# A change to a kernel

A Trainium2 kernel in raw Bass. Each change is traced through the code before it is run; then its result is given, and at the end why.

## The inputs

From the reference program:

~~~python
kernel_name = 'mk_gnn_resnorm_d2_gnn_r32_0d35b0'
~~~

The reference program's inputs, by name, type and shape:

~~~text
x: float32 [3125, 128]
src: int32 [100000]
dst: int32 [100000]
edge_type_4: int32 [100000]
L0_gnn_Wq: float32 [128, 128]
L0_gnn_bq: float32 [128]
L0_gnn_Wk: float32 [128, 128]
L0_gnn_bk: float32 [128]
L0_gnn_Wv: float32 [128, 128]
L0_gnn_bv: float32 [128]
L0_gnn_Wo: float32 [128, 128]
L0_gnn_bo: float32 [128]
L1_gnn_W_msg: float32 [512, 128]
L1_gnn_b_msg: float32 [512]
L1_gnn_w_ih: float32 [384, 128]
L1_gnn_w_hh: float32 [384, 128]
L1_gnn_b_ih: float32 [384]
L1_gnn_b_hh: float32 [384]
~~~

## The kernel

This version passes the check below. Parts that the changes do not touch are left out, as marked.

~~~python
import concourse.bass as bass
from concourse import mybir
from contextlib import ExitStack
def gnn_program(nc, x, src, dst, etype, Wq, bq, Wk, bk, Wv, bv, Wo, bo, W_msg, b_msg,
                w_ih, w_hh, b_ih, b_hh, out):
    f32, bf16, i32 = mybir.dt.float32, mybir.dt.bfloat16, mybir.dt.int32
    f16, f8, u8 = mybir.dt.float16, mybir.dt.float8e4, mybir.dt.uint8
    ALU = mybir.AluOpType
    ACT = mybir.ActivationFunctionType
    AX = mybir.AxisListType.X
    P = 128
    NODES, D = x.shape
    EDGES = src.shape[0]
    HEADS = 8
    DK = D // HEADS
    TYPES = W_msg.shape[0] // D
    STEPS = 4
    EPS = 1e-5
    BIG = 1.0e30
    BLOCKS = (NODES + P - 1) // P
    PADN = BLOCKS * P
    TAILN = NODES - (BLOCKS - 1) * P
    FULLT = EDGES // P
    TAILE = EDGES - FULLT * P
    TILES = FULLT + (TAILE > 0)
    GRP, GROUPS = 4, 4
    TURN = GRP * GROUPS
    TURNS = (TILES + BLOCKS - 1 + TURN - 1) // TURN
    VISITS = TURNS * TURN
    VROWS = (VISITS + P - 1) // P
    VPAD = VROWS * P
    NO_NODE = 1 << 20
    CHUNKS = P // HEADS
    VPC = VISITS // CHUNKS
    SEQ = VPC * P
    assert CHUNKS * VPC == VISITS
    BANK = 512
    ACC_BANKS = (PADN + BANK - 1) // BANK
    WIN = 4
    PAIRS = BLOCKS * TYPES
    WCOLS = PAIRS * WIN
    WINDOWS = (NODES + WIN - 1) // WIN
    WPB = P // WIN
    WGRP = 8
    WVISITS = TURNS * GROUPS * WGRP
    assert WVISITS >= TILES + WINDOWS
    WROWS = (WVISITS + P - 1) // P
    WPAD = WROWS * P
    WK = (WINDOWS + P - 1) // P
    WSLOTS = 4
    COUNT_OFF = WSLOTS * BANK
    EXACT = 16
    EXACT_CODE = 0x58
    LO = 2048.0
    CH = [(c * BANK, min(BANK, PADN - c * BANK)) for c in range(ACC_BANKS)]
    ctx = ExitStack()
    with ctx:
        def sb(name, shape, dt):
            return ctx.enter_context(nc.sbuf_tensor(name, shape, dt))
        def sem(name):
            return ctx.enter_context(nc.semaphore(name))
        class Chain:
            def __init__(self, eng, name):
                self.eng, self.sem, self.base, self.n = eng, sem(name), 0, 0
            def turn(self, turn, per_turn):
                self.base, self.n = turn * per_turn, 0
            def link(self, instruction):
                self.n += 1
                instruction.then_inc(self.sem, 1)
                self.eng.wait_ge(self.sem, self.base + self.n)
        kv_d = nc.dram_tensor("kv_rows", [PADN, 2 * D], f32, kind="Internal").ap()
        msg_d = nc.dram_tensor("msg_rows", [PADN * TYPES, D], f32, kind="Internal").ap()
        v_d = nc.dram_tensor("v_of_visits", [P, VISITS, D], f32, kind="Internal").ap()
        edges_d = nc.dram_tensor("edge_tiles", [VPAD, 3 * P], i32, kind="Internal").ap()
        edges_v = edges_d.rearrange("t (k e) -> t k e", k=3)
        BLK_I = PAIRS * P // 4
        counts_d = nc.dram_tensor("counts", [BLOCKS * P, BLK_I], i32, kind="Internal").ap()
        PS = ctx.enter_context(nc.psum_tensor("PS", [P, 8 * BANK], f32))
        def bank(k, n=BANK):
            return PS[:, k * BANK:k * BANK + n]
        ident = sb("ident", [P, P], f32)
        identb = sb("identb", [P, P], bf16)
        iota_row = sb("iota_row", [P, P], f32)
        iota_col = sb("iota_col", [P, 1], f32)
        visit_col = sb("visit_col", [P, VROWS], f32)
        visit_i = sb("visit_i", [P, VROWS], i32)
        ones = sb("ones", [P, P], f32)
        zerob = sb("zerob", [P, BANK], bf16)
        pad_rows = sb("pad_rows", [P, 3 * P], i32)
        last_dst = sb("last_dst", [P, VROWS], i32)
# ... lines 91 to 107 left out
        count_sb = sb("count_sb", [P, PAIRS], f32)
        bmsg_t = sb("bmsg_t", [TYPES, D], f32)
        codes = sb("codes", [P, STEPS * ACC_BANKS], f32)
        code_max = sb("code_max", [P, 1], f32)
        flag_f = sb("flag_f", [1, 1], f32)
        flag_i = sb("flag_i", [1, 1], i32)
        rel = sb("rel", [P, VPAD], f32)
        key = sb("key", [P, VPC + VPAD + VPC], f32)
        src_i = sb("src_i", [P, VPAD], i32)
        pair_i = sb("pair_i", [P, VPAD], i32)
# ... lines 118 to 129 left out
        brz = sb("brz", [P, 2], f32)
# ... lines 131 to 141 left out
        cut_at = [0]
        def cut(n):
            cut_at[0] += n
            assert cut_at[0] <= 4 * (SEQ + 2 * P)
            return region[:, cut_at[0] - n:cut_at[0]]
# ... lines 147 to 149 left out
        base_tables = cut_at[0]
# ... lines 151 to 155 left out
        cut_at[0] = base_tables
# ... lines 157 to 162 left out
        cut_at[0] += cut_at[0] % 2
        below_w = cut(WK * 2 * WINDOWS // 4 * 2).bitcast(bf16)[:, 0:VROWS * WINDOWS].rearrange("p (r w) -> p r w", r=VROWS)
        passed_w = scores[:, :, :].rearrange("p v h -> p (v h)").bitcast(bf16)[:, 0:WK * WPAD].rearrange("p (k v) -> p k v", k=WK)
        cut_at[0] = base_tables
        wedges = cut(WROWS * 3 * P).bitcast(i32).rearrange("p (r k e) -> p r k e", r=WROWS, k=3)
        wf = [cut(WPAD) for _ in range(4)]
        whi_i = wedges[:, :, 1, :]
        cut_at[0] = 0
        acc = cut(2 * BLK_I).bitcast(i32).rearrange("p (s c) -> p s c", s=2)
        cut_at[0] = base_tables
# ... lines 173 to 183 left out
        cut_at[0] = 0
        seq_s, seq_r, seq_a, seq_b = (cut(SEQ + 2 * P) for _ in range(4))
        cut_at[0] = 0
        x_again = cut(PADN)
        x1 = cut(PADN)
        hT = cut(PADN)
# ... lines 190 to 195 left out
        cut_at[0] = base_rings
# ... lines 197 to 200 left out
        gates = x_again[:, 0:2 * 3 * BANK].rearrange("p (s k n) -> p s k n", s=2, k=3)
# ... lines 202 to 206 left out
        sum_b = flat[:, PADN + 2 * BANK:PADN + 6 * BANK].rearrange("p (s n) -> p s n", s=4)
        s_w, s_x, s_b, s_pad, s_iota = sem("weights_in"), sem("x_in"), sem("bias_in"), sem("pad_rows_set"), sem("iota_done")
        s_edges, s_last = sem("edge_tiles_written"), sem("last_dst_in")
        s_const, s_xpad = sem("constants_set"), sem("x_padding_zeroed")
        s_wt, s_wc = sem("weights_transposed"), sem("weights_copied")
        s_xt, s_xc = sem("x_transposed"), sem("xT_copied")
        s_qkv, s_qkvc, s_kvd = sem("qkv_ready"), sem("qkv_copied"), sem("kv_rows_written")
        s_wvis, s_wfree, s_evac = sem("window_visit_done"), sem("window_onehots_built"), sem("window_counts_copied")
        s_flush = [sem(f"counts_written{k}") for k in range(2)]
        s_we, s_wff, s_wft, s_wrow = sem("window_edges_in"), sem("window_fields_ready"), sem("window_fields_transposed"), sem("window_rows_ready")
        s_wcp = sem("window_copied")
        s_ctz, s_cnt, s_ctt = sem("count_banks_zeroed"), sem("edge_counts_copied"), sem("edge_counts_transposed")
        s_ctc, s_hn, s_hh, s_hd, s_hl = sem("countT_copied"), sem("h_natural"), sem("h_high_ready"), sem("h_rest_ready"), sem("h_low_ready")
        s_cin = [sem(f"counts_loaded{k}") for k in range(4)]
        s_dense, s_chk, s_shi, s_sb = sem("block_product_done"), sem("codes_checked"), sem("high_sum_copied"), sem("block_sum_ready")
        s_r, s_rTc, s_g1, s_g2 = sem("message_sums_ready"), sem("rT_copied"), sem("gate_products_ready"), sem("i_n_product_ready")
        s_sr, s_sz, s_np, s_tn, s_hu = sem("r_gate_ready"), sem("z_gate_ready"), sem("candidate_input_ready"), sem("candidate_ready"), sem("state_updated")
        s_cm, s_cmr, s_flag, s_hfin = sem("code_max_ready"), sem("code_row_ready"), sem("flag_ready"), sem("last_h_product")
        s_fht, s_fhtc = sem("fallback_x1_transposed"), sem("fallback_hT_copied")
        s_below, s_left, s_passed, s_blk = sem("below_ready"), sem("tiles_before_ready"), sem("passed_ready"), sem("visit_blocks_ready")
        s_tile, s_ve, s_vf, s_vt = sem("visit_tiles_ready"), sem("visit_edges_in"), sem("visit_fields_ready"), sem("fields_transposed")
        s_vfree, s_vi, s_off = sem("field_bank_free"), sem("visit_arrays_ready"), sem("visit_offsets_ready")
        s_g = [sem(f"kv_gathered{g}") for g in range(GROUPS)]
        s_stage, s_gfree = sem("indices_staged"), sem("kv_group_scored")
        s_vsp = [sem(f"v_spilled{g}") for g in range(GROUPS)]
        s_oh, s_oht, s_ohtc, s_qe, s_pr = sem("onehot_built"), sem("onehot_transposed"), sem("onehotT_copied"), sem("q_of_edges_ready"), sem("q_bank_read")
        s_keyx, s_scx = sem("keys_spread"), sem("scores_spread")
        s_keyT, s_keyTc, s_scT, s_scTc = sem("key_transposed"), sem("keyT_copied"), sem("score_transposed"), sem("scoreT_copied")
        s_cr, s_crc, s_cc = sem("carry_rows_ready"), sem("carry_row_set"), sem("carry_column_ready")
        s_cols, s_sub, s_exp = sem("carry_inputs_set"), sem("score_less_max"), sem("exp_done")
        s_alpha, s_alT, s_alc = sem("alpha_ready"), sem("alpha_transposed"), sem("alpha_copied")
        s_vin = [sem(f"v_loaded{g}") for g in range(GROUPS)]
        s_av, s_sum = sem("weighted_v_ready"), sem("att_group_summed")
        s_zero = sem("sum_banks_zeroed")
        s_attc, s_o, s_x2, s_res = sem("att_copied"), sem("o_product_ready"), sem("x_again_in"), sem("residual_ready")
        s_lnv, s_lnr, s_lnc, s_sq = sem("ln_centred"), sem("ln_root"), sem("ln_varsum"), sem("ln_squared")
        s_x1, s_ht, s_htc = sem("x1_ready"), sem("x1_transposed"), sem("hT_copied")
        s_m, s_mc = sem("messages_ready"), sem("messages_copied")
# ... lines 245 to 253 left out
        NW = len(weights)
# ... lines 255 to 257 left out
        W_BATCHES = [(k, min(4, NW - k)) for k in range(0, NW, 4)]
        X_BATCHES = [(k, min(4, BLOCKS - k)) for k in range(0, BLOCKS, 4)]
        G_BATCHES = [(k, min(4, VPC - k)) for k in range(0, VPC, 4)]
        FIELD_PARTS = [(0, 4), (4, VROWS - 4)]
        biases = ([(bqkv_b[:, k * D:(k + 1) * D], b) for k, b in enumerate((bq, bk, bv))]
                  + [(bo_b[:, :], bo), (bmsg_b[:, :], b_msg)])
        def flag_value(eng):
            return eng.value_load(flag_i[0:1, 0:1], min_val=0, max_val=1)
        def psT(g):
            return bank(5).bitcast(bf16)[:, (g % 2) * BANK:(g % 2 + 1) * BANK]
        @block.sync
        def _(sp):
            sp.wait_ge(s_pad, 2)
            for k, a in enumerate((src, dst, etype)):
                sp.dma_start(edges_v[0:FULLT, k, :], a[0:FULLT * P].rearrange("(t e) -> t e", e=P)).then_inc(s_edges, 16)
                sp.dma_start(edges_v[FULLT:TILES, k, 0:TAILE], a[FULLT * P:EDGES].rearrange("(t e) -> t e", t=1)).then_inc(s_edges, 16)
                sp.dma_start(edges_v[FULLT:TILES, k, TAILE:P], pad_rows[0:1, k * P + TAILE:(k + 1) * P]).then_inc(s_edges, 16)
# ... lines 275 to 285 left out
                with nc.allow_non_contiguous_dma(reason="a few hundred bias elements"):
                    sp.dma_start(to[:, :], b.rearrange("(k p) -> p k", p=P)).then_inc(s_b, 16)
            sp.wait_ge(s_edges, 16 * 10)
            with nc.allow_non_contiguous_dma(reason="one element of each tile"):
                sp.dma_start(last_dst[:, :], edges_d.rearrange("(r p) c -> p r c", p=P)[:, :, 2 * P - 1:2 * P].rearrange("p r c -> p (r c)")).then_inc(s_last, 16)
            sp.dma_start(bmsg_t[:, :], b_msg.rearrange("(t f) -> t f", t=TYPES)).then_inc(s_b, 16)
            for n, (b0, nb) in enumerate(X_BATCHES):
                sp.wait_ge(s_qkvc, b0 + nb)
                sp.dma_start(kv_d[b0 * P:(b0 + nb) * P, :].rearrange("(b p) c -> p b c", p=P),
                             kv_st[:, b0 * 2 * D:(b0 + nb) * 2 * D].rearrange("p (b c) -> p b c", b=nb)).then_inc(s_kvd, 16)
# ... lines 296 to 340 left out
        @block.gpsimd
        def _(pool):
            ch = Chain(pool, "pool_chain")
            ch.link(nc.gpsimd.memset(pad_rows[:, :], 0))
            nc.gpsimd.memset(pad_rows[:, P:2 * P], NO_NODE).then_inc(s_pad, 2)
            nc.gpsimd.iota(ints, [[1, WPAD]], base=0, channel_multiplier=0).then_inc(s_iota, 1)
            nc.gpsimd.iota(wtile_i[:, :], [[P, WROWS]], base=0, channel_multiplier=1).then_inc(s_iota, 1)
            nc.gpsimd.iota(visit_i[:, :], [[P, VROWS]], base=0, channel_multiplier=1).then_inc(s_iota, 1)
            pool.wait_ge(s_edges, 16 * 10)
            pool.wait_ge(s_tile, 1)
            for r in range(WROWS):
                nc.gpsimd.indirect_dma_start(
                    out=wedges[:, r, :, :].rearrange("p k e -> p (k e)"), out_offset=None, in_=edges_d[:, :],
                    in_offset=bass.IndirectOffsetOnAxis(ap=wtile_i[:, r:r + 1], axis=0)).then_inc(s_we, 16)
            pool.wait_ge(s_wft, 2)
            for r in range(VROWS):
                nc.gpsimd.indirect_dma_start(
                    out=visit_edges[:, r, :, :].rearrange("p k e -> p (k e)"), out_offset=None, in_=edges_d[:, :],
                    in_offset=bass.IndirectOffsetOnAxis(ap=tile_i[:, r:r + 1], axis=0)).then_inc(s_ve, 16)
            pool.wait_ge(s_kvd, 16 * len(X_BATCHES))
            pool.wait_ge(s_vt, 2)
            with pool.Fori(0, TURNS) as i:
                for g in range(GROUPS):
                    pool.wait_ge(s_gfree, i * GROUPS + g + 1)
                    pool.wait_ge(s_vsp[g], 16 * (i + 1))
                    pool.wait_ge(s_stage, i * GROUPS + g + 1)
                    pool.nop(nofuse=True)
                    for j in range(GRP):
                        nc.gpsimd.indirect_dma_start(
                            out=kv_g[:, g, j, :], out_offset=None, in_=kv_d[:, :],
                            in_offset=bass.IndirectOffsetOnAxis(ap=stage[:, g, j:j + 1], axis=0)).then_inc(s_g[g], 16)
            pool.wait_ge(s_flag, 1)
            with pool.If(flag_value(pool) > 0):
                with pool.Fori(0, STEPS) as s:
                    for k in range(4):
                        pool.wait_ge(s_md[k], 16 * len(range(k, BLOCKS, 4)) * (s + 1) + 16)
                    pool.nop(nofuse=True)
                    with pool.Fori(0, TURNS) as i:
                        for g in range(GROUPS):
                            pool.wait_ge(s_msum, (s * TURNS + i) * GROUPS + g + 1)
                            pool.wait_ge(s_mstage, (s * TURNS + i) * GROUPS + g + 1)
                            pool.nop(nofuse=True)
                            for j in range(GRP):
                                nc.gpsimd.indirect_dma_start(
                                    out=g_ring[:, g, j, :], out_offset=None, in_=msg_d[:, :],
                                    in_offset=bass.IndirectOffsetOnAxis(ap=stage[:, g, j:j + 1], axis=0)).then_inc(s_mg[g], 16)
        @block.scalar
        def _(act):
            ch = Chain(act, "act_chain")
            for n, (k0, nk) in enumerate(W_BATCHES):
                act.wait_ge(s_wt, n + 1)
                for k in range(k0, k0 + nk):
                    last = nc.scalar.copy(wT[k], bank(n % 2)[:, (k - k0) * D:(k - k0 + 1) * D])
                last.then_inc(s_wc, 1)
            for n, (b0, nb) in enumerate(X_BATCHES):
                act.wait_ge(s_xt, n + 1)
# ... lines 397 to 403 left out
            def copy_windows(first, windows, slot):
                _, left = nc.values_load_multi_w_load_instructions(
                    wleave_row[0:1, bass.ds(first, windows)], engines=(mybir.EngineType.Activation,), min_val=1, max_val=WPAD + WGRP)
                to = acc[:, slot, :].bitcast(f8).rearrange("p (j n) -> p j n", j=PAIRS)
                for w in range(windows):
                    act.wait_ge(s_wvis, left[w])
                    act.nop(nofuse=True)
                    nc.scalar.copy(to[:, :, w * WIN:(w + 1) * WIN],
                                   bank(w % WSLOTS, WCOLS).rearrange("p (j n) -> p j n", j=PAIRS), saturate=False).then_inc(s_wcp, 1)
                    act.wait_ge(s_wcp, first + w + 1)
                    nc.scalar.copy(bank(w % WSLOTS, WCOLS), zerob[:, 0:WCOLS]).then_inc(s_evac, 1)
# ... lines 415 to 450 left out
            def layernorm_root(turn):
                act.wait_ge(s_lnv, turn)
                nc.scalar.activation(hT[:, :], x1[:, :] if turn == 1 else x_again[:, :], ACT.Square).then_inc(s_sq, 1)
                act.wait_ge(s_lnc, turn)
                nc.scalar.activation(ln_var[:, :], ln_sum[:, :], ACT.Sqrt, bias=eps_col[:, :], scale=1.0 / D).then_inc(s_lnr, 1)
# ... lines 456 to 462 left out
            LB = len(X_BATCHES)
            with act.Fori(0, STEPS) as s:
# ... lines 465 to 469 left out
                def chunk(c, blocks):
                    n = blocks * P
                    t = s * ACC_BANKS + c
                    for k in range(blocks):
                        act.wait_ge(s_dense, s * BLOCKS + c * 4 + k + 5)
                        nc.scalar.copy(s_hi[:, k % 2, :], bank(2 * (k % 2))).then_inc(s_shi, 1)
                    act.wait_ge(s_r, t + 1)
                    nc.scalar.copy(rT[:, 0, 0:n], bank(4, n)).then_inc(s_rTc, 1)
                    act.wait_ge(s_g1, t + 1)
                    nc.scalar.activation(gates[:, 0, 0, 0:n], bank(5, n), ACT.Sigmoid, bias=brz[:, 0:1]).then_inc(s_sr, 1)
                    nc.scalar.activation(gates[:, 0, 1, 0:n], bank(6, n), ACT.Sigmoid, bias=brz[:, 1:2]).then_inc(s_sz, 1)
                    act.wait_ge(s_np, t + 1)
                    nc.scalar.activation(gates[:, 0, 2, 0:n], gates[:, 0, 2, 0:n], ACT.Tanh, bias=bih[:, 2:3]).then_inc(s_tn, 1)
                with act.Fori(0, ACC_BANKS - 1) as c:
                    chunk(c, 4)
                chunk(ACC_BANKS - 1, BLOCKS - 4 * (ACC_BANKS - 1))
            act.wait_ge(s_flag, 1)
            with act.If(flag_value(act) > 0):
                for n, (b0, nb) in enumerate(X_BATCHES):
                    act.wait_ge(s_fht, n + 1)
                    nc.scalar.copy(hT[:, b0 * P:(b0 + nb) * P], bank(n % 2)[:, 0:nb * P]).then_inc(s_fhtc, 1)
                for g in range(GROUPS):
                    nc.scalar.copy(stage[:, g, :], pair_i[:, g * GRP:(g + 1) * GRP]).then_inc(s_mstage, 1)
                with act.Fori(0, STEPS) as s:
                    with act.Fori(0, TURNS) as i:
# ... lines 495 to 511 left out
        def _(dve):
            ch = Chain(dve, "dve_chain")
            link = ch.link
            V = nc.vector
# ... lines 516 to 531 left out
            link(V.tensor_scalar(limit_w, iota_w[:, 0:WINDOWS], float(WIN), float(WIN), ALU.mult, ALU.add))
            V.tensor_scalar(ident[:, :], iota_row[:, :], iota_col[:, :], None, ALU.is_equal)
            V.tensor_scalar(identb[:, :], iota_row[:, :], iota_col[:, :], None, ALU.is_equal).then_inc(s_const, 1)
            dve.wait_ge(s_last, 16)
            link(V.tensor_copy(last_dstf[:, :], last_dst[:, :]))
            V.tensor_tensor(below[:, :, :], last_dstf[:, :].unsqueeze(2).to_broadcast([P, VROWS, BLOCKS - 1]),
                            limit[:, :].unsqueeze(1).to_broadcast([P, VROWS, BLOCKS - 1]), ALU.is_lt)
            V.tensor_tensor(below_w, last_dstf[:, :].unsqueeze(2).to_broadcast([P, VROWS, WINDOWS]),
                            limit_w.unsqueeze(1).to_broadcast([P, VROWS, WINDOWS]), ALU.is_lt).then_inc(s_below, 1)
            dve.wait_ge(s_left, 1)
            link(V.tensor_tensor(leave[:, :], bank(4)[0:BLOCKS - 1, 0:1], iota_col[0:BLOCKS - 1, :], ALU.add))
# ... lines 543 to 561 left out
            def pack(row, n, bits, to, extra):
                part = row.rearrange("a (q k) -> a q k", k=4)
                acc_ = row_first[0:1, 0:n // 4]
                link(V.scalar_tensor_tensor(out=acc_, in0=part[:, :, 1], scalar=float(1 << bits), in1=part[:, :, 0], op0=ALU.mult, op1=ALU.add))
                link(V.scalar_tensor_tensor(out=acc_, in0=part[:, :, 2], scalar=float(1 << 2 * bits), in1=acc_, op0=ALU.mult, op1=ALU.add))
                link(V.scalar_tensor_tensor(out=acc_, in0=part[:, :, 3], scalar=float(1 << 3 * bits), in1=acc_, op0=ALU.mult, op1=ALU.add))
                if extra is None:
                    return V.tensor_copy(to, acc_)
                return V.tensor_tensor(to, acc_, extra, ALU.add)
# ... lines 571 to 629 left out
            def build_onehot(to, v):
                return V.tensor_tensor(to, rel[:, bass.ds(v, GRP)].unsqueeze(2).to_broadcast([P, GRP, P]),
                                       iota_row[:, :].unsqueeze(1).to_broadcast([P, GRP, P]), ALU.is_equal)
# ... lines 633 to 642 left out
            with dve.Fori(0, TURNS) as i:
                lc.turn(i, 2 * GROUPS)
                for g in range(GROUPS):
# ... lines 646 to 662 left out
                    dve.nop(nofuse=True)
                    V.tensor_copy(stage[:, g, :], src_i[:, bass.ds(i * TURN + TURN + g * GRP, GRP)]).then_inc(s_stage, 1)
                    V.tensor_reduce(scores[:, bass.ds(i * TURN + g * GRP, GRP), :],
                                    p.rearrange("p (j h c) -> p j h c", j=GRP, h=HEADS), AX, ALU.add).then_inc(s_gfree, 1)
            dve.wait_ge(s_qe, GROUPS * TURNS)
            V.tensor_copy(count_sb[:, :], PS[:, COUNT_OFF:COUNT_OFF + PAIRS]).then_inc(s_cnt, 1)
            for g in range(GROUPS):
                dve.wait_ge(s_vsp[g], 16 * (TURNS + 1))
            for k in range(2):
# ... lines 672 to 691 left out
            def scan(data, to, reverse, op0, op1, initial):
                reset = seq_r[:, 1:SEQ + 1] if reverse else seq_r[:, 0:SEQ]
                data, to = data[:, 0:SEQ], to[:, 0:SEQ]
                if reverse:
                    data, to, reset = data[:, ::-1], to[:, ::-1], reset[:, ::-1]
                link(V.tensor_tensor_scan(to, reset, data, initial, op0, op1))
# ... lines 698 to 753 left out
            def layernorm(frm, centred, to, turn):
                def nodes(a):
                    return a.rearrange("p (b c) -> p b c", c=D)
                link(V.tensor_reduce(ln_sum[:, :], nodes(frm), AX, ALU.add))
                link(V.tensor_scalar(ln_sum[:, :], ln_sum[:, :], 1.0 / D, None, ALU.mult))
                V.tensor_tensor(nodes(centred), nodes(frm), ln_sum[:, :].unsqueeze(2).to_broadcast([P, BLOCKS, D]),
                                ALU.subtract).then_inc(s_lnv, 1)
                dve.wait_ge(s_sq, turn)
                V.tensor_reduce(ln_sum[:, :], nodes(hT), AX, ALU.add).then_inc(s_lnc, 1)
                dve.wait_ge(s_lnr, turn)
                link(V.reciprocal(ln_sum[:, :], ln_var[:, :]))
                return V.tensor_tensor(nodes(to), nodes(centred), ln_sum[:, :].unsqueeze(2).to_broadcast([P, BLOCKS, D]), ALU.mult)
# ... lines 766 to 768 left out
            LB = len(X_BATCHES)
# ... lines 770 to 840 left out
        def _(pe):
            T = nc.tensor
            def tr(to, frm, k=P, idn=None):
                return T.transpose(to, frm, (ident if idn is None else idn)[0:k, 0:k])
# ... lines 845 to 853 left out
            for n, (b0, nb) in enumerate(X_BATCHES):
                if n >= 2:
                    pe.wait_ge(s_xc, n - 1)
                for b in range(b0, b0 + nb):
                    last = tr(bank(2 + n % 2)[:, (b - b0) * P:(b - b0 + 1) * P], x_nat[:, b * P:(b + 1) * P])
                last.then_inc(s_xt, 1)
            pe.wait_ge(s_below, 1)
            for r in range(VROWS):
                T.matmul(bank(4)[0:BLOCKS - 1, 0:1], lhsT=below[:, r, :], rhs=ones[:, 0:1], start=(r == 0), stop=(r == VROWS - 1))
            for k in range(WK):
# ... lines 864 to 909 left out
            def load(row, at):
                _, vals = nc.values_load_multi_w_load_instructions(
                    row[0:1, bass.ds(at, 1)], engines=(mybir.EngineType.PE,), min_val=0, max_val=1 << 20)
                return vals[0]
            def block_of(word, j):
                return (word >> (5 * j)) & 31
            def node_of(word, j):
                return nc.s_assert_within(block_of(word, j) * P, 0, PADN - P, skip_runtime_bounds_check_because="the staircase ends at the last block")
# ... lines 918 to 984 left out
            def zero_sums():
                for k, (a, n) in enumerate(CH):
                    T.matmul(bank(k, n), lhsT=zerob[:, 0:P], rhs=zerob[:, 0:n], start=True, stop=True)
# ... lines 988 to 1020 left out
            LB = len(X_BATCHES)
# ... lines 1022 to 1035 left out
                    def messages(k):
                        pe.wait_ge(s_sb, s * BLOCKS + c * 4 + k + 1)
                        for ty in range(TYPES):
                            T.matmul(bank(4)[:, k * P:(k + 1) * P], lhsT=wmsgT[:, ty * D:(ty + 1) * D], rhs=sum_b[:, k, ty * P:(ty + 1) * P],
                                     start=(ty == 0), stop=False)
                        pe.nop(nofuse=True)
                        return T.matmul(bank(4)[:, k * P:(k + 1) * P], lhsT=bmsg_t[:, :], rhs=countT[:, bass.ds(c * BANK + k * P, P)],
                                        start=False, stop=True)
# ... lines 1044 to 1070 left out
            pe.wait_ge(s_cm, 1)
            tr(bank(0)[0:1, 0:P], code_max[:, :]).then_inc(s_cmr, 1)
            pe.wait_ge(s_flag, 1)
            with pe.If(flag_value(pe) > 0):
                for n, (b0, nb) in enumerate(X_BATCHES):
                    if n >= 2:
                        pe.wait_ge(s_fhtc, n - 1)
                    for b in range(b0, b0 + nb):
                        last = tr(bank(n % 2)[:, (b - b0) * P:(b - b0 + 1) * P], x1[:, b * P:(b + 1) * P])
                    last.then_inc(s_fht, 1)
                pe.wait_ge(s_fhtc, len(X_BATCHES))
                pe.sem_inc(s_msum, GROUPS)
                pe.sem_inc(s_h, len(CH))
                with pe.Fori(0, STEPS) as s:
# ... lines 1085 to 1118 left out
_INS = ['x', 'src', 'dst', 'edge_type_4', 'L0_gnn_Wq', 'L0_gnn_bq', 'L0_gnn_Wk', 'L0_gnn_bk', 'L0_gnn_Wv', 'L0_gnn_bv',
        'L0_gnn_Wo', 'L0_gnn_bo', 'L1_gnn_W_msg', 'L1_gnn_b_msg', 'L1_gnn_w_ih', 'L1_gnn_w_hh', 'L1_gnn_b_ih', 'L1_gnn_b_hh']
def kernel(**inputs):
# ... lines 1122 to 1127 left out
    for name in _INS:
        a = _np.ascontiguousarray(inputs[name])
        arrays[f"in_{name}"] = a
        args.append(nc.dram_tensor(f"in_{name}", a.shape, _mybir.dt.from_np(a.dtype), kind="ExternalInput").ap())
    shape = inputs['x'].shape
    args.append(nc.dram_tensor("out_0", shape, _mybir.dt.float32, kind="ExternalOutput").ap())
# ... lines 1134 to 1137 left out
~~~

## The check

Each version is built for the chip and then run in the instruction-level simulator with its race detector on. The run must end, and the outputs must be finite and agree with the reference within bounds. A version can fail by a data race, a semaphore race, a deadlock, NaN or inf, wrong values, a read of memory that it has not written, or a refusal by the build. The simulator fills memory that was never written with NaN and refuses most reads of bytes that still belong to an earlier tile.

## Change 1, to the kernel above

~~~diff
--- before.py
+++ after.py
@@ -73,6 +73,7 @@
         v_d = nc.dram_tensor("v_of_visits", [P, VISITS, D], f32, kind="Internal").ap()
         edges_d = nc.dram_tensor("edge_tiles", [VPAD, 3 * P], i32, kind="Internal").ap()
         edges_v = edges_d.rearrange("t (k e) -> t k e", k=3)
+        sorted_d = [nc.dram_tensor(f"edges_by_digit{k}", [TILES * P, 3], i32, kind="Internal").ap() for k in range(2)]
         BLK_I = PAIRS * P // 4
         counts_d = nc.dram_tensor("counts", [BLOCKS * P, BLK_I], i32, kind="Internal").ap()
         PS = ctx.enter_context(nc.psum_tensor("PS", [P, 8 * BANK], f32))
@@ -111,6 +112,13 @@
         code_max = sb("code_max", [P, 1], f32)
         flag_f = sb("flag_f", [1, 1], f32)
         flag_i = sb("flag_i", [1, 1], i32)
+        next_dst = sb("next_dst", [P, VROWS], i32)
+        fall_col = sb("fall_col", [P, 1], f32)
+        unsorted_f = sb("unsorted_f", [1, 1], f32)
+        unsorted_i = sb("unsorted_i", [1, 1], i32)
+        place_f = sb("place_f", [P, 2], f32)
+        place_st = sb("place_st", [P, 2], i32)
+        record_st = sb("record_st", [P, 2, 3], i32)
         rel = sb("rel", [P, VPAD], f32)
         key = sb("key", [P, VPC + VPAD + VPC], f32)
         src_i = sb("src_i", [P, VPAD], i32)
@@ -163,6 +171,17 @@
         cut_at[0] += cut_at[0] % 2
         below_w = cut(WK * 2 * WINDOWS // 4 * 2).bitcast(bf16)[:, 0:VROWS * WINDOWS].rearrange("p (r w) -> p r w", r=VROWS)
         passed_w = scores[:, :, :].rearrange("p v h -> p (v h)").bitcast(bf16)[:, 0:WK * WPAD].rearrange("p (k v) -> p k v", k=WK)
+        cut_at[0] = base_tables + 2 * WPAD + WINDOWS
+        dst_rows = cut(VROWS * P).bitcast(i32).rearrange("p (r e) -> p r e", r=VROWS)
+        falls = cut(VROWS * P).rearrange("p (r e) -> p r e", r=VROWS)
+        rows_i = cut(VROWS * 3 * P).bitcast(i32)
+        rows_f = cut(VROWS * 3 * P).rearrange("p (r k e) -> p r k e", r=VROWS, k=3)
+        record_i = cut(3 * TILES).bitcast(i32).rearrange("p (t k) -> p t k", k=3)
+        digit_f = cut(TILES)
+        digit_i = key[:, 0:TILES].bitcast(i32)
+        digit_hot = rel[:, 0:2 * P].rearrange("p (s n) -> p s n", s=2)
+        ranked = rel[:, 2 * P:4 * P].rearrange("p (s n) -> p s n", s=2)
+        before, not_before, histogram = (src_i[:, k * P:(k + 1) * P].bitcast(f32) for k in range(3))
         cut_at[0] = base_tables
         wedges = cut(WROWS * 3 * P).bitcast(i32).rearrange("p (r k e) -> p r k e", r=WROWS, k=3)
         wf = [cut(WPAD) for _ in range(4)]
@@ -207,6 +226,12 @@
         sum_b = flat[:, PADN + 2 * BANK:PADN + 6 * BANK].rearrange("p (s n) -> p s n", s=4)
         s_w, s_x, s_b, s_pad, s_iota = sem("weights_in"), sem("x_in"), sem("bias_in"), sem("pad_rows_set"), sem("iota_done")
         s_edges, s_last = sem("edge_tiles_written"), sem("last_dst_in")
+        s_fall, s_fallr, s_unsorted = sem("falls_ready"), sem("falls_transposed"), sem("unsorted_flag_ready")
+        s_rows, s_rowf, s_fields, s_digit = sem("sort_rows_in"), sem("sort_rows_ready"), sem("sort_fields_transposed"), sem("digits_ready")
+        s_dhot, s_dhist, s_base = sem("digit_onehot_built"), sem("digit_onehot_used"), sem("histogram_spread")
+        s_rank, s_rankr, s_place = sem("places_ready"), sem("places_read"), sem("record_staged")
+        s_scat = [sem(f"records_scattered{k}") for k in range(2)]
+        s_resort = sem("sorted_edges_written")
         s_const, s_xpad = sem("constants_set"), sem("x_padding_zeroed")
         s_wt, s_wc = sem("weights_transposed"), sem("weights_copied")
         s_xt, s_xc = sem("x_transposed"), sem("xT_copied")
@@ -215,21 +240,20 @@
         s_flush = [sem(f"counts_written{k}") for k in range(2)]
         s_we, s_wff, s_wft, s_wrow = sem("window_edges_in"), sem("window_fields_ready"), sem("window_fields_transposed"), sem("window_rows_ready")
         s_wcp = sem("window_copied")
-        s_ctz, s_cnt, s_ctt = sem("count_banks_zeroed"), sem("edge_counts_copied"), sem("edge_counts_transposed")
+        s_ctz, s_ctt = sem("count_banks_zeroed"), sem("edge_counts_transposed")
         s_ctc, s_hn, s_hh, s_hd, s_hl = sem("countT_copied"), sem("h_natural"), sem("h_high_ready"), sem("h_rest_ready"), sem("h_low_ready")
         s_cin = [sem(f"counts_loaded{k}") for k in range(4)]
         s_dense, s_chk, s_shi, s_sb = sem("block_product_done"), sem("codes_checked"), sem("high_sum_copied"), sem("block_sum_ready")
         s_r, s_rTc, s_g1, s_g2 = sem("message_sums_ready"), sem("rT_copied"), sem("gate_products_ready"), sem("i_n_product_ready")
-        s_sr, s_sz, s_np, s_tn, s_hu = sem("r_gate_ready"), sem("z_gate_ready"), sem("candidate_input_ready"), sem("candidate_ready"), sem("state_updated")
-        s_cm, s_cmr, s_flag, s_hfin = sem("code_max_ready"), sem("code_row_ready"), sem("flag_ready"), sem("last_h_product")
-        s_fht, s_fhtc = sem("fallback_x1_transposed"), sem("fallback_hT_copied")
+        s_sr, s_np, s_tn, s_hu = sem("r_gate_ready"), sem("candidate_input_ready"), sem("candidate_ready"), sem("state_updated")
+        s_cm, s_cmr, s_flag = sem("code_max_ready"), sem("code_row_ready"), sem("flag_ready")
         s_below, s_left, s_passed, s_blk = sem("below_ready"), sem("tiles_before_ready"), sem("passed_ready"), sem("visit_blocks_ready")
         s_tile, s_ve, s_vf, s_vt = sem("visit_tiles_ready"), sem("visit_edges_in"), sem("visit_fields_ready"), sem("fields_transposed")
         s_vfree, s_vi, s_off = sem("field_bank_free"), sem("visit_arrays_ready"), sem("visit_offsets_ready")
         s_g = [sem(f"kv_gathered{g}") for g in range(GROUPS)]
         s_stage, s_gfree = sem("indices_staged"), sem("kv_group_scored")
         s_vsp = [sem(f"v_spilled{g}") for g in range(GROUPS)]
-        s_oh, s_oht, s_ohtc, s_qe, s_pr = sem("onehot_built"), sem("onehot_transposed"), sem("onehotT_copied"), sem("q_of_edges_ready"), sem("q_bank_read")
+        s_oh, s_oht, s_ohtc, s_qe = sem("onehot_built"), sem("onehot_transposed"), sem("onehotT_copied"), sem("q_of_edges_ready")
         s_keyx, s_scx = sem("keys_spread"), sem("scores_spread")
         s_keyT, s_keyTc, s_scT, s_scTc = sem("key_transposed"), sem("keyT_copied"), sem("score_transposed"), sem("scoreT_copied")
         s_cr, s_crc, s_cc = sem("carry_rows_ready"), sem("carry_row_set"), sem("carry_column_ready")
@@ -237,8 +261,7 @@
         s_alpha, s_alT, s_alc = sem("alpha_ready"), sem("alpha_transposed"), sem("alpha_copied")
         s_vin = [sem(f"v_loaded{g}") for g in range(GROUPS)]
         s_av, s_sum = sem("weighted_v_ready"), sem("att_group_summed")
-        s_zero = sem("sum_banks_zeroed")
-        s_attc, s_o, s_x2, s_res = sem("att_copied"), sem("o_product_ready"), sem("x_again_in"), sem("residual_ready")
+        s_attc, s_o, s_x2 = sem("att_copied"), sem("o_product_ready"), sem("x_again_in")
         s_lnv, s_lnr, s_lnc, s_sq = sem("ln_centred"), sem("ln_root"), sem("ln_varsum"), sem("ln_squared")
         s_x1, s_ht, s_htc = sem("x1_ready"), sem("x1_transposed"), sem("hT_copied")
         s_m, s_mc = sem("messages_ready"), sem("messages_copied")
@@ -263,6 +286,9 @@
                   + [(bo_b[:, :], bo), (bmsg_b[:, :], b_msg)])
         def flag_value(eng):
             return eng.value_load(flag_i[0:1, 0:1], min_val=0, max_val=1)
+        def unsorted_value(eng):
+            return eng.value_load(unsorted_i[0:1, 0:1], min_val=0, max_val=1)
+        SORT_PARTS = [(0, TILES // P, P), (TILES // P, 1, TILES % P)]
         def psT(g):
             return bank(5).bitcast(bf16)[:, (g % 2) * BANK:(g % 2 + 1) * BANK]
         @block.sync
@@ -286,9 +312,31 @@
                 with nc.allow_non_contiguous_dma(reason="a few hundred bias elements"):
                     sp.dma_start(to[:, :], b.rearrange("(k p) -> p k", p=P)).then_inc(s_b, 16)
             sp.wait_ge(s_edges, 16 * 10)
+            sp.dma_start(dst_rows, edges_v[:, 1, :].rearrange("(r p) e -> p r e", p=P)).then_inc(s_last, 16)
+            def load_last():
+                with nc.allow_non_contiguous_dma(reason="one element of each tile"):
+                    sp.dma_start(last_dst[:, :], edges_d.rearrange("(r p) c -> p r c", p=P)[:, :, 2 * P - 1:2 * P].rearrange("p r c -> p (r c)")).then_inc(s_last, 16)
+            load_last()
             with nc.allow_non_contiguous_dma(reason="one element of each tile"):
-                sp.dma_start(last_dst[:, :], edges_d.rearrange("(r p) c -> p r c", p=P)[:, :, 2 * P - 1:2 * P].rearrange("p r c -> p (r c)")).then_inc(s_last, 16)
+                sp.dma_start(next_dst[:, 0:VROWS - 1], edges_d[1:VPAD - P + 1, :].rearrange("(r p) c -> p r c", p=P)[:, :, P:P + 1].rearrange("p r c -> p (r c)")).then_inc(s_last, 16)
+                sp.dma_start(next_dst[0:P - 1, VROWS - 1:VROWS], edges_d[VPAD - P + 1:VPAD, P:P + 1]).then_inc(s_last, 16)
             sp.dma_start(bmsg_t[:, :], b_msg.rearrange("(t f) -> t f", t=TYPES)).then_inc(s_b, 16)
+            sp.wait_ge(s_unsorted, 1)
+            with sp.If(unsorted_value(sp) > 0):
+                for k in range(3):
+                    if k:
+                        for m in range(2):
+                            sp.wait_ge(s_scat[m], 16 * (TILES // 2 * k + 1))
+                    rows_v = edges_d[0:TILES, :] if k == 0 else sorted_d[k - 1].rearrange("(t e) k -> t (e k)", e=P)
+                    for r0, nr, tiles in SORT_PARTS:
+                        sp.dma_start(rows_i[0:tiles, r0 * 3 * P:(r0 + nr) * 3 * P].rearrange("p (r c) -> p r c", r=nr),
+                                     rows_v[r0 * P:r0 * P + (nr - 1) * P + tiles, :].rearrange("(r p) c -> p r c", p=tiles)).then_inc(s_rows, 16)
+                sp.wait_ge(s_rowf, 3)
+                for r0, nr, tiles in SORT_PARTS:
+                    sp.dma_start(edges_d[r0 * P:r0 * P + (nr - 1) * P + tiles, :].rearrange("(r p) c -> p r c", p=tiles),
+                                 rows_f[0:tiles, r0:r0 + nr, :, :].bitcast(i32).rearrange("p r k e -> p r (k e)")).then_inc(s_resort, 16)
+                sp.wait_ge(s_resort, 32)
+                load_last()
             for n, (b0, nb) in enumerate(X_BATCHES):
                 sp.wait_ge(s_qkvc, b0 + nb)
                 sp.dma_start(kv_d[b0 * P:(b0 + nb) * P, :].rearrange("(b p) c -> p b c", p=P),
@@ -341,11 +389,27 @@
         @block.gpsimd
         def _(pool):
             ch = Chain(pool, "pool_chain")
+            nc.gpsimd.memset(next_dst[:, :], NO_NODE)
             ch.link(nc.gpsimd.memset(pad_rows[:, :], 0))
             nc.gpsimd.memset(pad_rows[:, P:2 * P], NO_NODE).then_inc(s_pad, 2)
             nc.gpsimd.iota(ints, [[1, WPAD]], base=0, channel_multiplier=0).then_inc(s_iota, 1)
             nc.gpsimd.iota(wtile_i[:, :], [[P, WROWS]], base=0, channel_multiplier=1).then_inc(s_iota, 1)
             nc.gpsimd.iota(visit_i[:, :], [[P, VROWS]], base=0, channel_multiplier=1).then_inc(s_iota, 1)
+            pool.wait_ge(s_unsorted, 1)
+            with pool.If(unsorted_value(pool) > 0):
+                for k in range(2):
+                    if k:
+                        for m in range(2):
+                            pool.wait_ge(s_scat[m], 16 * (TILES // 2 * k + 1))
+                    pool.nop(nofuse=True)
+                    with pool.Fori(0, TILES // 2) as i:
+                        for m in range(2):
+                            pool.wait_ge(s_place, k * TILES + 2 * i + m + 1)
+                            pool.nop(nofuse=True)
+                            nc.gpsimd.indirect_dma_start(
+                                out=sorted_d[k][:, :], out_offset=bass.IndirectOffsetOnAxis(ap=place_st[:, m:m + 1], axis=0),
+                                in_=record_st[:, m, :], in_offset=None).then_inc(s_scat[m], 16)
+                pool.wait_ge(s_resort, 32)
             pool.wait_ge(s_edges, 16 * 10)
             pool.wait_ge(s_tile, 1)
             for r in range(WROWS):
@@ -386,7 +450,6 @@
                                     in_offset=bass.IndirectOffsetOnAxis(ap=stage[:, g, j:j + 1], axis=0)).then_inc(s_mg[g], 16)
         @block.scalar
         def _(act):
-            ch = Chain(act, "act_chain")
             for n, (k0, nk) in enumerate(W_BATCHES):
                 act.wait_ge(s_wt, n + 1)
                 for k in range(k0, k0 + nk):
@@ -477,7 +540,7 @@
                     nc.scalar.copy(rT[:, 0, 0:n], bank(4, n)).then_inc(s_rTc, 1)
                     act.wait_ge(s_g1, t + 1)
                     nc.scalar.activation(gates[:, 0, 0, 0:n], bank(5, n), ACT.Sigmoid, bias=brz[:, 0:1]).then_inc(s_sr, 1)
-                    nc.scalar.activation(gates[:, 0, 1, 0:n], bank(6, n), ACT.Sigmoid, bias=brz[:, 1:2]).then_inc(s_sz, 1)
+                    nc.scalar.activation(gates[:, 0, 1, 0:n], bank(6, n), ACT.Sigmoid, bias=brz[:, 1:2])
                     act.wait_ge(s_np, t + 1)
                     nc.scalar.activation(gates[:, 0, 2, 0:n], gates[:, 0, 2, 0:n], ACT.Tanh, bias=bih[:, 2:3]).then_inc(s_tn, 1)
                 with act.Fori(0, ACC_BANKS - 1) as c:
@@ -486,8 +549,8 @@
             act.wait_ge(s_flag, 1)
             with act.If(flag_value(act) > 0):
                 for n, (b0, nb) in enumerate(X_BATCHES):
-                    act.wait_ge(s_fht, n + 1)
-                    nc.scalar.copy(hT[:, b0 * P:(b0 + nb) * P], bank(n % 2)[:, 0:nb * P]).then_inc(s_fhtc, 1)
+                    act.wait_ge(s_ht, len(X_BATCHES) + n + 1)
+                    nc.scalar.copy(hT[:, b0 * P:(b0 + nb) * P], bank(n % 2)[:, 0:nb * P]).then_inc(s_htc, 1)
                 for g in range(GROUPS):
                     nc.scalar.copy(stage[:, g, :], pair_i[:, g * GRP:(g + 1) * GRP]).then_inc(s_mstage, 1)
                 with act.Fori(0, STEPS) as s:
@@ -532,7 +595,68 @@
             link(V.tensor_scalar(limit_w, iota_w[:, 0:WINDOWS], float(WIN), float(WIN), ALU.mult, ALU.add))
             V.tensor_scalar(ident[:, :], iota_row[:, :], iota_col[:, :], None, ALU.is_equal)
             V.tensor_scalar(identb[:, :], iota_row[:, :], iota_col[:, :], None, ALU.is_equal).then_inc(s_const, 1)
-            dve.wait_ge(s_last, 16)
+            dve.wait_ge(s_last, 16 * 4)
+            V.tensor_tensor(falls[:, :, 0:P - 1], dst_rows[:, :, 0:P - 1], dst_rows[:, :, 1:P], ALU.is_gt)
+            link(V.tensor_tensor(falls[:, :, P - 1:P].rearrange("p r e -> p (r e)"), last_dst[:, :], next_dst[:, :], ALU.is_gt))
+            V.tensor_reduce(fall_col[:, :], falls.rearrange("p r e -> p (r e)"), AX, ALU.max).then_inc(s_fall, 1)
+            dve.wait_ge(s_fallr, 1)
+            link(V.tensor_reduce(unsorted_f[:, :], bank(4)[0:1, 0:P], AX, ALU.max))
+            V.tensor_copy(unsorted_i[:, :], unsorted_f[:, :]).then_inc(s_unsorted, 1)
+            dve.wait_ge(s_unsorted, 1)
+            with dve.If(unsorted_value(dve) > 0):
+                V.tensor_scalar(before, iota_row[:, :], iota_col[:, :], None, ALU.is_gt)
+                link(V.tensor_scalar(not_before, iota_row[:, :], iota_col[:, :], None, ALU.is_le))
+                rc = Chain(dve, "dve_rank_chain")
+                for m in range(2):
+                    dve.sem_inc(s_scat[m], 16)
+                for k in range(2):
+                    kv = "p (r k e) -> p r k e" if k == 0 else "p (r e k) -> p r k e"
+                    dve.wait_ge(s_rows, 32 * (k + 1))
+                    for r0, nr, tiles in SORT_PARTS:
+                        ins = V.tensor_copy(rows_f[0:tiles, r0:r0 + nr, :, :],
+                                            rows_i[0:tiles, r0 * 3 * P:(r0 + nr) * 3 * P].rearrange(kv, r=nr, k=3))
+                    ins.then_inc(s_rowf, 1)
+                    dve.wait_ge(s_fields, k + 1)
+                    for f_ in range(3):
+                        link(V.tensor_copy(record_i[:, :, f_], PS[:, 2 * f_ * BANK:2 * f_ * BANK + TILES]))
+                    if k == 0:
+                        link(V.tensor_scalar(digit_i, record_i[:, :, 1], P - 1, None, ALU.bitwise_and))
+                        V.tensor_copy(digit_f, digit_i).then_inc(s_digit, 1)
+                    else:
+                        link(V.tensor_scalar(digit_i, record_i[:, :, 1], 7, None, ALU.logical_shift_right))
+                        link(V.tensor_copy(digit_f, digit_i))
+                        V.tensor_scalar(digit_f, digit_f, float(P - 1), None, ALU.min).then_inc(s_digit, 1)
+                    dve.wait_ge(s_digit, k + 1)
+                    def digit_onehot(i, m):
+                        return V.tensor_tensor(digit_hot[:, m, :], digit_f[:, bass.ds(2 * i + m, 1)].to_broadcast([P, P]), iota_row[:, :], ALU.is_equal)
+                    with dve.Fori(0, TILES // 2) as i:
+                        for m in range(2):
+                            dve.wait_ge(s_dhist, 2 * k * TILES + 2 * i + m + 1)
+                            dve.nop(nofuse=True)
+                            digit_onehot(i, m).then_inc(s_dhot, 1)
+                    dve.wait_ge(s_dhist, (2 * k + 1) * TILES + 2)
+                    V.tensor_copy(histogram, bank(0)[:, 0:1].to_broadcast([P, P])).then_inc(s_base, 1)
+                    with dve.Fori(0, TILES // 2) as i:
+                        rc.turn(i + k * (TILES // 2), 2)
+                        for m in range(2):
+                            dve.wait_ge(s_dhist, (2 * k + 1) * TILES + 2 * i + m + 1)
+                            dve.nop(nofuse=True)
+                            digit_onehot(i, m).then_inc(s_dhot, 1)
+                            dve.wait_ge(s_dhot, (2 * k + 1) * TILES + 2 * i + m + 1)
+                            dve.wait_ge(s_rank, k * TILES + 2 * i + m + 1)
+                            V.tensor_tensor(ranked[:, m, :], bank(1, P), digit_hot[:, m, :], ALU.mult).then_inc(s_rankr, 1)
+                            dve.wait_ge(s_rankr, k * TILES + 2 * i + m + 1)
+                            rc.link(V.tensor_reduce(place_f[:, m:m + 1], ranked[:, m, :], AX, ALU.add))
+                            dve.wait_ge(s_scat[m], 16 * (TILES // 2 * k + i + 1))
+                            dve.nop(nofuse=True)
+                            V.tensor_copy(place_st[:, m:m + 1], place_f[:, m:m + 1])
+                            V.tensor_copy(record_st[:, m, :], record_i[:, bass.ds(2 * i + m, 1), :].rearrange("p t k -> p (t k)")).then_inc(s_place, 1)
+                dve.wait_ge(s_rows, 96)
+                for r0, nr, tiles in SORT_PARTS:
+                    ins = V.tensor_copy(rows_f[0:tiles, r0:r0 + nr, :, :].bitcast(i32),
+                                        rows_i[0:tiles, r0 * 3 * P:(r0 + nr) * 3 * P].rearrange("p (r e k) -> p r k e", r=nr, k=3))
+                ins.then_inc(s_rowf, 1)
+                dve.wait_ge(s_last, 16 * 5)
             link(V.tensor_copy(last_dstf[:, :], last_dst[:, :]))
             V.tensor_tensor(below[:, :, :], last_dstf[:, :].unsqueeze(2).to_broadcast([P, VROWS, BLOCKS - 1]),
                             limit[:, :].unsqueeze(1).to_broadcast([P, VROWS, BLOCKS - 1]), ALU.is_lt)
@@ -665,7 +789,7 @@
                     V.tensor_reduce(scores[:, bass.ds(i * TURN + g * GRP, GRP), :],
                                     p.rearrange("p (j h c) -> p j h c", j=GRP, h=HEADS), AX, ALU.add).then_inc(s_gfree, 1)
             dve.wait_ge(s_qe, GROUPS * TURNS)
-            V.tensor_copy(count_sb[:, :], PS[:, COUNT_OFF:COUNT_OFF + PAIRS]).then_inc(s_cnt, 1)
+            V.tensor_copy(count_sb[:, :], PS[:, COUNT_OFF:COUNT_OFF + PAIRS])
             for g in range(GROUPS):
                 dve.wait_ge(s_vsp[g], 16 * (TURNS + 1))
             for k in range(2):
@@ -857,6 +981,39 @@
                 for b in range(b0, b0 + nb):
                     last = tr(bank(2 + n % 2)[:, (b - b0) * P:(b - b0 + 1) * P], x_nat[:, b * P:(b + 1) * P])
                 last.then_inc(s_xt, 1)
+            pe.wait_ge(s_fall, 1)
+            tr(bank(4)[0:1, 0:P], fall_col[:, :]).then_inc(s_fallr, 1)
+            pe.wait_ge(s_unsorted, 1)
+            with pe.If(unsorted_value(pe) > 0):
+                pe.wait_ge(s_wc, len(W_BATCHES))
+                pe.wait_ge(s_xc, len(X_BATCHES))
+                pe.sem_inc(s_dhist, 2)
+                for k in range(2):
+                    pe.wait_ge(s_rowf, k + 1)
+                    for f_ in range(3):
+                        for r0, nr, tiles in SORT_PARTS:
+                            for r in range(r0, r0 + nr):
+                                last = tr(PS[:, 2 * f_ * BANK + r * P:2 * f_ * BANK + r * P + tiles], rows_f[0:tiles, r, f_, :], k=tiles)
+                    last.then_inc(s_fields, 1)
+                    pe.wait_ge(s_digit, k + 1)
+                    T.matmul(bank(0)[:, 0:1], lhsT=zerob[:, 0:P], rhs=zerob[:, 0:1], start=True, stop=True)
+                    pe.nop(nofuse=True)
+                    with pe.Fori(0, TILES // 2) as i:
+                        for m in range(2):
+                            pe.wait_ge(s_dhot, 2 * k * TILES + 2 * i + m + 1)
+                            pe.nop(nofuse=True)
+                            T.matmul(bank(0)[:, 0:1], lhsT=digit_hot[:, m, :], rhs=ones[:, 0:1], start=False, stop=True, skip_group_check=True).then_inc(s_dhist, 1)
+                    pe.wait_ge(s_base, k + 1)
+                    T.matmul(bank(1, P), lhsT=histogram, rhs=before, start=True, stop=True)
+                    pe.nop(nofuse=True)
+                    with pe.Fori(0, TILES // 2) as i:
+                        for m in range(2):
+                            pe.wait_ge(s_dhot, (2 * k + 1) * TILES + 2 * i + m + 1)
+                            pe.nop(nofuse=True)
+                            T.matmul(bank(1, P), lhsT=before, rhs=digit_hot[:, m, :], start=False, stop=True, skip_group_check=True).then_inc(s_rank, 1)
+                            pe.wait_ge(s_rankr, k * TILES + 2 * i + m + 1)
+                            pe.nop(nofuse=True)
+                            T.matmul(bank(1, P), lhsT=not_before, rhs=digit_hot[:, m, :], start=False, stop=True, skip_group_check=True).then_inc(s_dhist, 1)
             pe.wait_ge(s_below, 1)
             for r in range(VROWS):
                 T.matmul(bank(4)[0:BLOCKS - 1, 0:1], lhsT=below[:, r, :], rhs=ones[:, 0:1], start=(r == 0), stop=(r == VROWS - 1))
@@ -1074,11 +1231,11 @@
             with pe.If(flag_value(pe) > 0):
                 for n, (b0, nb) in enumerate(X_BATCHES):
                     if n >= 2:
-                        pe.wait_ge(s_fhtc, n - 1)
+                        pe.wait_ge(s_htc, len(X_BATCHES) + n - 1)
                     for b in range(b0, b0 + nb):
                         last = tr(bank(n % 2)[:, (b - b0) * P:(b - b0 + 1) * P], x1[:, b * P:(b + 1) * P])
-                    last.then_inc(s_fht, 1)
-                pe.wait_ge(s_fhtc, len(X_BATCHES))
+                    last.then_inc(s_ht, 1)
+                pe.wait_ge(s_htc, 2 * len(X_BATCHES))
                 pe.sem_inc(s_msum, GROUPS)
                 pe.sem_inc(s_h, len(CH))
                 with pe.Fori(0, STEPS) as s:
~~~

### Trace

1. The diff, hunk by hunk.
   - DRAM `sorted_d[0..1]`, [TILES*P, 3] i32.
   - Small SBUF tensors: `next_dst`, `fall_col`, `unsorted_f/_i`, `place_f`, `place_st`, `record_st`.
   - Views cut from `region` at `base_tables + 2*WPAD + WINDOWS`, plus aliases on `key`, `rel`, `src_i`.
   - Semaphores: 16 sort ones plus "dve_rank_chain" added. Removed: `s_cnt`, `s_sz`, `s_hfin`, `s_fht`, `s_fhtc`, `s_pr`, `s_zero`, `s_res`, "act_chain".
   - SP: `dst_rows`, `last_dst` and two `next_dst` loads; a sort branch.
   - Pool: memset of `next_dst`; a scatter branch.
   - ACT: unused chain removed; `s_sz` increment dropped; fallback moved to `s_ht`/`s_htc`.
   - DVE: falls test, flag, radix branch; `s_cnt` increment dropped.
   - PE: transpose into bank 4, radix branch, renamed fallback waits.

2. Which path runs? The old kernel has no sort, and its staircase comes from `last_dst` compared with block limits ("the staircase ends at the last block"). It passes, which suggests that `dst` arrives sorted. The flag is then 0, and the unconditional part matters most. The branch must still build, and is traced in case it runs.

3. Initialisation of `next_dst`. Pool issues `memset(next_dst, NO_NODE)` with no increment, then a linked memset, then the memset raising `s_pad` by 2. SP begins with `sp.wait_ge(s_pad, 2)`. Each Pool core takes instructions in turn and the last memset completes only when all cores have signalled, so the first has landed as well. The loads cover columns 0..VROWS-2, and partitions 0..126 of the last column. Element [127, VROWS-1] keeps NO_NODE. Every byte has a writer.

4. Do the row ranges agree? `edges_d[1:VPAD-P+1]` has VPAD-P = (VROWS-1)*P rows, so [p, r] holds row r*P+p+1, column P: the first dst of the next tile. `last_dst` takes column 2P-1 of row r*P+p. The final slice has 127 rows. The `dst_rows` load reads all VPAD rows; the tenth `s_edges` DMA, presumably the padding rows, is in a left-out line.

5. `s_last`: four DMAs, 64 in total, and DVE waits `16 * 4`. Only the full sum gives 64, so no early engine completion can pass it. The fifth load is issued after `s_unsorted`, hence after that wait, and only in the branch: 80, matched by `16 * 5`.

6. Falls on DVE. The first `tensor_tensor` writes columns 0..126 and the linked one column 127. ScalarE/VectorE queues are strict FIFO by the Trainium skill's PSUM page; the link also waits before the reduce reads. Dtype: i32 up to 2^20 compared in fp32 is exact below 2^24, as the VectorE page states. For sorted data 0 > 0 nowhere; padding compares NO_NODE with NO_NODE, giving false. The flag is 0.

7. Bank 4. PE waits `s_fall`, transposes [128,1] to `bank(4)[0:1,0:P]` in fp32, with `ident` already used by the x transposes. DVE waits `s_fallr`, reads and links, then raises `s_unsorted`. PE waits `s_unsorted` before its next bank-4 matmul, and that matmul also waits `s_below`. No two engines meet in the bank. All four branching engines wait `s_unsorted >= 1` before loading `unsorted_i`; one increment only.

8. Could the new SP wait close a cycle? `s_unsorted` needs PE past the x transposes, which need `s_xc` from ACT and the loads SP issued earlier. It needs DVE past constants, which need Pool's iotas; those precede Pool's own new wait. SP's delayed kv stores are waited by Pool only later, at `s_kvd`. The printed lines contain no cycle.

9. Region overlap. `dst_rows` and `falls` start after 2*WPAD+WINDOWS words, the extent of two WPAD tables plus `limit_w`, which must survive. `below_w`, further on, is written by DVE after its wait on `s_fallr`, which PE raises only after the reduce's `s_fall`. Pool's `wedges` gather waits `s_tile`, after the falls. Exact cuts at lines 147-162 are left out, so other early residents cannot be checked. Size: the new cuts take 8*VPAD + 4*TILES words, where the limit is 32*VISITS + 1024; the earlier 7*WPAD cut already fits, and the gap appears ample. `rel` needs 4P and VROWS exceeds 4 by `FIELD_PARTS`.

10. Removed signals. A waiter on a removed name in an unseen unchanged line would be a NameError at build; apart from the fallback's waits and increments, which move to `s_ht`/`s_htc`, the diff deletes only increments or unused declarations in view. Is gate z still ordered for DVE? The z activation precedes Tanh on ACT's FIFO, whose `s_tn` increment remains, and the r gate is on `s_sr`. For `count_sb`, the reading PE lines are left out; later DVE increments follow in order.

11. Fallback names: ACT waits `s_ht >= LB+n+1`, and PE's increments continue the old LB. PE waits `s_htc >= LB+n-1` before reusing a bank, and 2*LB at the end. With LB earlier increments each count matches; the earlier section is left out. It runs only when the count flag is set.

12. Radix counts, in case the branch runs. `s_dhist` starts at 2. Tile t in the histogram of pass 0 waits t+1, so tile 2 needs 3, i.e. tile 0's matmul. After the loop it holds TILES+2; the rank loop's tile 0 waits TILES+1, and pass 1 starts at 2*TILES+2 against 2*TILES+1. The last matches likewise.

13. `s_scat[m]`: DVE adds 16 first; iteration i waits 16*(i+1), so the previous scatter from slot m has landed before `place_st` and `record_st` are rewritten. One DMA per semaphore is in flight. SP before pass 1 waits 16*(TILES/2+1): all scatters. `TILES // 2` would drop a tile if TILES were odd; its value is not printed, and it touches only the branch.

14. Radix arithmetic. `histogram` times `before` gives the sum of counts of smaller digits; `before` with the one-hot adds earlier edges; `not_before` adds the rest afterwards. Bank 1 starts with `start=True`, and that matmul sets bits on all its columns, so later ones add. PE waits `s_rankr` before overwriting what DVE reads. Padding has digits 0 and then min(8192,127)=127, hence last. Bank 0's fields are copied before `s_digit`.

15. Build legality. DVE reads at most one PSUM operand per instruction; Pool touches no PSUM; scatters are on Pool; HWDGE loads do not cast. Net semaphores grow by 8; the printed names come to about 130, well below the 256 of the Trainium skill's overview. The new SBUF tensors hold tens of bytes per partition.

16. Weighing. The riskiest new access is the `dst_rows` load into shared `region`, closed as far as printed by the cut past the live tables and by DVE's wait on `s_fallr` ahead of `below_w`. Next come the two concurrent scatters, which go to distinct places and probably never run. No printed line fails; unseen cuts and an unseen TILES remain. The forecast is a pass.

Verdict before the run: it passes the check (chance of passing: 80 in 100).

### Result

The version deadlocked.

~~~text
DeadlockException: Deadlock detected!
simulate(): machine quiescent with 52 timeline(s) still parked — deadlock:
  core 0 I-123: parked on SemWait { wait: SyncWait { sync_type: semaphore, id: 130, ant_name: Some("qkv_copied"), wait_mode: sem_ge_imm, wait_value: Some(4), wait_reg: None }, receive_overhead_ns: 0 }
  core 0 I-2828: parked on SemWait { wait: SyncWait { sync_type: semaphore, id: 248, ant_name: Some("dve_chain"), wait_mode: sem_ge_imm, wait_value: Some(17), wait_reg: None }, receive_overhead_ns: 7 }
  core 0 I-4402: parked on SemWait { wait: SyncWait { sync_type: semaphore, id: 168, ant_name: Some("below_ready"), wait_mode: sem_ge_imm, wait_value: Some(1), wait_reg: None }, receive_overhead_ns: 29 }
[cut]
~~~

## Trying a fix

The printed part of the message, cut after three entries, parks DVE at `dve_chain` >= 17, PE at `below_ready` >= 1 and SP at `qkv_copied` >= 4. PE stands past its sort branch, so the flag was 0 and the branches were skipped. But `link` raises `ch.n` while the kernel is built, and the change puts ten links under `dve.If`: one for `not_before`, six for `record_i`, one for the first digit and two for the second. The link after the branch, on `last_dstf`, likely waits for 17 although only 7 increments can come. `s_below` then never rises, and PE and SP stay behind it. Branch links need a count of their own. `dve_rank_chain` exists only there, and reusing it adds no semaphore when `dve_chain` already holds id 248. Its loop base must then include the straight-line links.

~~~diff
--- before.py
+++ after.py
@@ -606,6 +606,6 @@
             with dve.If(unsorted_value(dve) > 0):
                 V.tensor_scalar(before, iota_row[:, :], iota_col[:, :], None, ALU.is_gt)
-                link(V.tensor_scalar(not_before, iota_row[:, :], iota_col[:, :], None, ALU.is_le))
                 rc = Chain(dve, "dve_rank_chain")
+                rc.link(V.tensor_scalar(not_before, iota_row[:, :], iota_col[:, :], None, ALU.is_le))
                 for m in range(2):
                     dve.sem_inc(s_scat[m], 16)
@@ -619,11 +619,11 @@
                     dve.wait_ge(s_fields, k + 1)
                     for f_ in range(3):
-                        link(V.tensor_copy(record_i[:, :, f_], PS[:, 2 * f_ * BANK:2 * f_ * BANK + TILES]))
+                        rc.link(V.tensor_copy(record_i[:, :, f_], PS[:, 2 * f_ * BANK:2 * f_ * BANK + TILES]))
                     if k == 0:
-                        link(V.tensor_scalar(digit_i, record_i[:, :, 1], P - 1, None, ALU.bitwise_and))
+                        rc.link(V.tensor_scalar(digit_i, record_i[:, :, 1], P - 1, None, ALU.bitwise_and))
                         V.tensor_copy(digit_f, digit_i).then_inc(s_digit, 1)
                     else:
-                        link(V.tensor_scalar(digit_i, record_i[:, :, 1], 7, None, ALU.logical_shift_right))
-                        link(V.tensor_copy(digit_f, digit_i))
+                        rc.link(V.tensor_scalar(digit_i, record_i[:, :, 1], 7, None, ALU.logical_shift_right))
+                        rc.link(V.tensor_copy(digit_f, digit_i))
                         V.tensor_scalar(digit_f, digit_f, float(P - 1), None, ALU.min).then_inc(s_digit, 1)
                     dve.wait_ge(s_digit, k + 1)
@@ -637,6 +637,7 @@
                     dve.wait_ge(s_dhist, (2 * k + 1) * TILES + 2)
                     V.tensor_copy(histogram, bank(0)[:, 0:1].to_broadcast([P, P])).then_inc(s_base, 1)
+                    linked = rc.base + rc.n
                     with dve.Fori(0, TILES // 2) as i:
-                        rc.turn(i + k * (TILES // 2), 2)
+                        rc.base, rc.n = 2 * i + linked, 0
                         for m in range(2):
                             dve.wait_ge(s_dhist, (2 * k + 1) * TILES + 2 * i + m + 1)
@@ -652,4 +653,5 @@
                             V.tensor_copy(place_st[:, m:m + 1], place_f[:, m:m + 1])
                             V.tensor_copy(record_st[:, m, :], record_i[:, bass.ds(2 * i + m, 1), :].rearrange("p t k -> p (t k)")).then_inc(s_place, 1)
+                    rc.base, rc.n = linked + 2 * (TILES // 2), 0
                 dve.wait_ge(s_rows, 96)
                 for r0, nr, tiles in SORT_PARTS:
~~~

With flag 0 the link on `last_dstf` waits for exactly the links that ran, and with flag 1 `dve_chain` is untouched by the branch, so both paths agree. On the rank chain the loops start from 5 and, with `TILES` even, from TILES + 10, after the straight-line links. No semaphore is added. The remaining risk is a second fault behind the deadlock, such as a race over unseen residents of `region`, which no printed line indicates. Chance of passing: 80 in 100.

The patched version passed the check.

The run confirms that the deadlock is gone. It was not run on a chip, and nothing shown says that the sort branch ran, so the new rank-chain bases are unproven. The patch cures the fault and gives up nothing. That the flag was 0 is shown by DVE's unmet wait on `dve_chain`, not by PE's place: PE would also stand there after finishing the branch, but with the branch taken every increment that the chain counted would come. That SP waits behind `s_below` is a guess at left-out lines.

## Why change 1 failed

The rule is in `Chain.link`: `self.n += 1` runs while the program is being built, but `instruction.then_inc(self.sem, 1)` acts only when the instruction executes. A chain's count is therefore right only if every link before a wait is executed on each path to it. Before the change no printed `If` held a link. A chip would hang as well: the Trainium skill's page on debugging hangs names unsatisfiable semaphore waits as a cause (not run).

The trace in hindsight. No step visited the `link` calls inside the branch as a count. Step 2 had already concluded "The flag is then 0". Step 8 nevertheless closed with "The printed lines contain no cycle", looking only for engines waiting on each other and not for a wait whose increments are skipped. Steps 12 to 14 checked the sort's other semaphores on the taken path only. `self.n += 1`, the calls under `dve.If` and the link just after it are all printed.

Step 15's "about 130, well below the 256" is weak too: the message's id for `dve_chain` shows that the ids run close to that limit. The patched version adds no semaphore. Step 16's "No printed line fails" is false.

To carry over. When a change puts calls to a helper that counts at build time inside a runtime `If`, work out its later waits with the branch skipped. The semaphore gets no increments from the skipped instructions, but the count has moved on.
